# A change to a kernel

A Trainium2 kernel in raw Bass. Each change is traced through the code before it is run; then its result is given, and at the end why.

## The inputs

The reference program's inputs, by name, type and shape:

~~~text
dense_ctx: float32 [2048, 16]
ids: int32 [2048, 32]
tbl_0: float32 [12500, 256]
tbl_1: float32 [1000, 256]
tbl_2: float32 [1250, 256]
tbl_3: float32 [12500, 256]
tbl_4: float32 [1250, 256]
tbl_5: float32 [1250, 256]
tbl_6: float32 [1000, 256]
tbl_7: float32 [12500, 256]
tbl_8: float32 [12500, 256]
tbl_9: float32 [1250, 256]
tbl_10: float32 [1250, 256]
tbl_11: float32 [1250, 256]
tbl_12: float32 [1250, 256]
tbl_13: float32 [1250, 256]
tbl_14: float32 [1250, 256]
tbl_15: float32 [1250, 256]
tbl_16: float32 [1250, 256]
tbl_17: float32 [12500, 256]
tbl_18: float32 [1000, 256]
tbl_19: float32 [1250, 256]
tbl_20: float32 [12500, 256]
tbl_21: float32 [12500, 256]
tbl_22: float32 [1250, 256]
tbl_23: float32 [1000, 256]
tbl_24: float32 [1000, 256]
tbl_25: float32 [1000, 256]
tbl_26: float32 [1250, 256]
tbl_27: float32 [1250, 256]
tbl_28: float32 [1000, 256]
tbl_29: float32 [1250, 256]
tbl_30: float32 [1250, 256]
tbl_31: float32 [1000, 256]
W_top1: float32 [512, 512]
b_top1: float32 [512]
W_top2: float32 [512, 256]
b_top2: float32 [256]
W_top3: float32 [256, 1]
~~~

## The kernel

This version passes the check below.

~~~python
from contextlib import ExitStack
import concourse.bass as bass
from concourse import mybir
P = 128
F32 = mybir.dt.float32
F32R = mybir.dt.float32r
U32 = mybir.dt.uint32
ALU = mybir.AluOpType
ACT = mybir.ActivationFunctionType
N_FEAT = 32
DEPTH = 256
HALVES = DEPTH // P
N_DENSE = 16
QUADS = P // 4
GROUP = 4
GROUPS = QUADS // GROUP
PAIRS = N_FEAT // 2
SLOTS = 8
LOOKED = (1, 6, 18)
N_LOOK = len(LOOKED)
ROW_TILES = 8
K_TILES = 5
LATE = 24 * 16
CORNERS = LATE + 8 * 16
CORNER = 8 * 8
def pair_rows():
    def row(m, i):
        return i * (2 * N_FEAT - i - 1) // 2 + (m - i - 1) if i < m else -1
    rows = [row(m, i) for m in range(8, 32) for i in range(16)]
    rows += [row(m, i) for m in range(24, 32) for i in range(16, 32)]
    for corner in (0, 16):
        rows += [row(corner + m, corner + i) for m in range(8) for i in range(8)]
    n_pairs = N_FEAT * (N_FEAT - 1) // 2
    for c in range(N_DENSE):
        rows[CORNERS + CORNER * (c // 8) + c % 8] = n_pairs + c
    assert sorted(r for r in rows if r >= 0) == list(range(n_pairs + N_DENSE))
    return rows
def build(nc, ids, ids_looked, dense, tables, w1, b1, w2, b2, w3, y):
    batch = dense.shape[0]
    TILES = batch // P
    H1, H2 = w1.shape[2], w2.shape[1]
    M1, M2 = H1 // P, H2 // P
    ROWS = tables[LOOKED[0]].shape[0] // ROW_TILES
    assert all(tables[f].shape[0] == ROWS * ROW_TILES and ROWS <= P for f in LOOKED)
    with ExitStack() as ctx:
        def sb(name, shape, dt=F32):
            return ctx.enter_context(nc.sbuf_tensor(name, shape, dt))
        def ps(name, shape):
            return ctx.enter_context(nc.psum_tensor(name, shape, F32))
        def sem(name):
            return ctx.enter_context(nc.semaphore(name))
        ids_sb = [sb(f"ids_sb{k}", [P, N_FEAT], U32) for k in range(2)]
        X = sb("X", [P, N_FEAT, DEPTH])
        XT = [sb(f"XT{k}", [P, HALVES, P, N_FEAT]) for k in range(2)]
        table_hi = [sb(f"table_hi{n}", [P, ROW_TILES, DEPTH], F32R) for n in range(N_LOOK)]
        table_lo = [sb(f"table_lo{n}", [P, ROW_TILES, DEPTH], F32R) for n in range(N_LOOK)]
        stage = XT[1][:, :, :, :].rearrange("p h b f -> p (h b f)")[:, 0:N_LOOK * ROW_TILES * DEPTH].rearrange(
            "p (n r d) -> p n r d", n=N_LOOK, r=ROW_TILES)
        row_of = sb("row_of", [P, ROW_TILES])
        ids_all = [sb(f"ids_all{k}", [P, N_LOOK, P], mybir.dt.int32) for k in range(2)]
        onehot = [sb(f"onehot{k}", [P, ROW_TILES, P], F32R) for k in range(2)]
        Z = sb("Z", [P, N_FEAT, QUADS])
        T = sb("T", [P, N_FEAT, N_FEAT])
        C = sb("C", [P, K_TILES * P])
        TT = sb("TT", [P, K_TILES, P])
        h1 = sb("h1", [P, M1, P])
        h2 = sb("h2", [P, M2, P])
        y_sb = sb("y_sb", [1, batch])
        dense_sb = sb("dense_sb", [P, TILES, N_DENSE])
        w1_sb = sb("w1_sb", [P, K_TILES, H1])
        w2_sb = sb("w2_sb", [P, M1, H2])
        w3_sb = sb("w3_sb", [P, M2])
        b1_sb = sb("b1_sb", [P, M1])
        b2_sb = sb("b2_sb", [P, M2])
        ident = sb("ident", [P, P])
        xt_ps = [ps(f"xt_ps{k}", [P, 2, HALVES, P]) for k in range(2)]
        dots_ps = [ps(f"dots_ps{k}", [P, GROUP, P]) for k in range(2)]
        look_ps = [ps(f"look_ps{k}", [P, 2, DEPTH]) for k in range(2)]
        bank_a = ps("bank_a", [P, 4, P])
        bank_b = ps("bank_b", [P, 4, P])
        banks = [bank_a, bank_b]
        tables_landed = [sem(f"tables_landed{n}") for n in range(N_LOOK)]
        hi_ready = sem("hi_ready")
        lo_ready = sem("lo_ready")
        row_of_ready = sem("row_of_ready")
        ids_all_landed = [sem(f"ids_all_landed{k}") for k in range(2)]
        onehot_ready = sem("onehot_ready")
        looked_up = sem("looked_up")
        x_by_act = sem("x_by_act")
        ids_landed = [sem(f"ids_landed{k}") for k in range(2)]
        gathered = [sem(f"gathered{f}") for f in range(N_FEAT)]
        dense_landed = sem("dense_landed")
        w1_landed = sem("w1_landed")
        w2_landed = sem("w2_landed")
        small_landed = sem("small_landed")
        ident_zeroed = sem("ident_zeroed")
        ident_ready = sem("ident_ready")
        ids_waited = sem("ids_waited")
        slots_waited = sem("slots_waited")
        turned = sem("turned")
        xt_by_dve = sem("xt_by_dve")
        xt_by_act = sem("xt_by_act")
        dots_done = sem("dots_done")
        z_by_dve = sem("z_by_dve")
        z_by_act = sem("z_by_act")
        z_turned = sem("z_turned")
        c_by_act = sem("c_by_act")
        c_turned = sem("c_turned")
        banks_free = sem("banks_free")
        tt_by_dve = sem("tt_by_dve")
        tt_by_act = sem("tt_by_act")
        h1_summed = sem("h1_summed")
        h1_ready = sem("h1_ready")
        h2_summed = sem("h2_summed")
        h2_ready = sem("h2_ready")
        y_summed = sem("y_summed")
        y_stored = sem("y_stored")
        y_q = y_sb[:, :].rearrange("o (t q j) -> o t j q", q=QUADS, j=4)
        ids_rows = ids_looked.rearrange("(o n) (t b) -> t o n b", o=1, b=P).broadcast_to([TILES, P, N_LOOK, P])
        ids_tiles = ids.bitcast(U32).rearrange("(t p) f -> t p f", p=P)
        block = ctx.enter_context(nc.Block())
        @block.sync
        def _(sp):
            def load_ids(t, k):
                sp.dma_start(ids_sb[k][:, :], ids_tiles[t]).then_inc(ids_landed[k], 16)
                sp.dma_start(ids_all[k][:, :, :], ids_rows[t]).then_inc(ids_all_landed[k], 16)
            for t in range(2):
                load_ids(t, t)
            for n, f in enumerate(LOOKED):
                sp.dma_start(stage[0:ROWS, n], tables[f].rearrange("(r p) d -> p r d", p=ROWS)
                             ).then_inc(tables_landed[n], 16)
            dense_q = dense.rearrange("(t q j) c -> j q t c", j=4, q=QUADS)
            for j in range(4):
                sp.dma_start(dense_sb[32 * j:32 * j + 32, :, :], dense_q[j]).then_inc(dense_landed, 16)
            sp.dma_start(w1_sb[:, :, :], w1.rearrange("k p n -> p k n")).then_inc(w1_landed, 16)
            sp.dma_start(w2_sb[:, :, :], w2.rearrange("(k p) n -> p k n", p=P)).then_inc(w2_landed, 16)
            sp.dma_start(b1_sb[:, :], b1).then_inc(small_landed, 16)
            sp.dma_start(b2_sb[:, :], b2).then_inc(small_landed, 16)
            sp.dma_start(w3_sb[:, :], w3).then_inc(small_landed, 16)
            with sp.Fori(1, TILES // 2) as i:
                for k in range(2):
                    sp.wait_ge(turned, PAIRS * (2 * i + k - 1))
                    load_ids(2 * i + k, k)
            sp.wait_ge(banks_free, TILES + 1)
            sp.dma_start(y.rearrange("b o -> o b"), y_sb[:, :]).then_inc(y_stored, 16)
            sp.wait_ge(y_stored, 16)
        @block.gpsimd
        def _(pool):
            def gather_tile(t, k, first=False):
                pool.wait_ge(ids_landed[k], 8 * (t - k) + 16)
                pool.sem_inc(ids_waited, 1)
                for f in range(N_FEAT):
                    if not first and f % SLOTS == 0:
                        pool.wait_ge(turned, PAIRS * (t - 1) + (f + SLOTS) // 2)
                        pool.sem_inc(slots_waited, 1)
                    if f in LOOKED:
                        continue
                    pool.indirect_dma_start(
                        X[:, f, :], None, tables[f], bass.IndirectOffsetOnAxis(ids_sb[k][:, f:f + 1], 0)
                    ).then_inc(gathered[f], 16)
            pool.memset(ident[:, :], 0.0).then_inc(ident_zeroed, 1)
            pool.wait_ge(ident_zeroed, 1)
            pool.affine_select(out=ident[:, :], in_=ident[:, :], compare_op=ALU.not_equal, fill=1.0,
                               base=0, pattern=[[-1, P]], channel_multiplier=1).then_inc(ident_ready, 1)
            pool.iota(row_of[:, :], pattern=[[ROWS, ROW_TILES]], base=0, channel_multiplier=1,
                      allow_small_or_imprecise_dtypes=True).then_inc(row_of_ready, 1)
            gather_tile(0, 0, first=True)
            with pool.Fori(1, TILES // 2) as i:
                gather_tile(2 * i - 1, 1)
                gather_tile(2 * i, 0)
            gather_tile(TILES - 1, 1)
        @block.tensor
        def _(pe):
            def turn_pair(t, pair, first=False):
                if not (first and pair < 2):
                    pe.wait_ge((xt_by_dve, xt_by_act)[pair % 2], PAIRS // 2 * t + pair // 2)
                for e in range(2):
                    f = 2 * pair + e
                    if f in LOOKED:
                        pe.wait_ge(x_by_act, N_LOOK * t + LOOKED.index(f) + 1)
                    else:
                        pe.wait_ge(gathered[f], 16 * (t + 1))
                    for h in range(HALVES):
                        last = pe.transpose(xt_ps[pair % 2][:, e, h, :], X[:, f, h * P:(h + 1) * P], ident[:, :])
                last.then_inc(turned, 1)
            def look_up(t, k, n):
                at = N_LOOK * t + n
                b = (k + n) % 2
                pe.wait_ge(onehot_ready, at + 1)
                if not (k == 0 and n < 2 and type(t) is int and t == 0):
                    pe.wait_ge(x_by_act, at - 1)
                parts = [(part, r) for part in (table_hi[n], table_lo[n]) for r in range(ROW_TILES)]
                for part, r in parts:
                    last = pe.matmul(look_ps[b][:, 0, :], onehot[b][0:ROWS, r, :], part[0:ROWS, r, :],
                                     start=(part, r) == parts[0], stop=(part, r) == parts[-1])
                last.then_inc(looked_up, 1)
            def dots_group(u, k, g, first=False):
                if g == 0:
                    pe.wait_ge(xt_by_dve, PAIRS // 2 * (u + 1))
                    pe.wait_ge(xt_by_act, PAIRS // 2 * (u + 1))
                if not (first and g < 2):
                    pe.wait_ge(z_by_dve, GROUPS * u + g - 1)
                    pe.wait_ge(z_by_act, GROUPS * u + g - 1)
                for quad in range(GROUP):
                    for h in range(HALVES):
                        for c in range(2):
                            b = 4 * (GROUP * g + quad) + 2 * c
                            rows = XT[k][:, h, b:b + 2, :].rearrange("p j f -> p (j f)")
                            lanes = slice(64 * c, 64 * c + 64)
                            last = pe.matmul(dots_ps[g % 2][lanes, quad, lanes], rows, rows,
                                             start=(h == 0), stop=(h == HALVES - 1))
                last.then_inc(dots_done, 1)
            def turn_c(u):
                pe.wait_ge(c_by_act, u + 2)
                pe.wait_ge(banks_free, u + 1)
                for n in range(K_TILES):
                    out = bank_a[:, n, :] if n < 4 else bank_b[:, 0, :]
                    last = pe.transpose(out, C[:, n * P:(n + 1) * P], ident[:, :])
                last.then_inc(c_turned, 1)
            def layer1(u, chunks):
                for m in chunks:
                    if m == 0:
                        pe.wait_ge(tt_by_dve, u + 1)
                        pe.wait_ge(tt_by_act, u + 1)
                    if m >= 2:
                        pe.wait_ge(h1_ready, M1 * u + m - 1)
                    for k in range(K_TILES):
                        last = pe.matmul(banks[m % 2][:, m, :], w1_sb[:, k, m * P:(m + 1) * P], TT[:, k, :],
                                         start=(k == 0), stop=(k == K_TILES - 1))
                    last.then_inc(h1_summed, 1)
            def layer2(u):
                pe.wait_ge(h1_ready, M1 * (u + 1))
                for m in range(M2):
                    for k in range(M1):
                        last = pe.matmul(banks[m % 2][:, m, :], w2_sb[:, k, m * P:(m + 1) * P], h1[:, k, :],
                                         start=(k == 0), stop=(k == M1 - 1))
                    last.then_inc(h2_summed, 1)
            def layer3(u):
                pe.wait_ge(h2_ready, M2 * (u + 1))
                for k in range(M2):
                    last = pe.matmul(bank_a[0:1, 3, :], w3_sb[:, k:k + 1], h2[:, k, :],
                                     start=(k == 0), stop=(k == M2 - 1))
                last.then_inc(y_summed, 1)
            def layers_after(pair, u):
                if pair == 4:
                    turn_c(u)
                if pair in (6, 7, 8, 9):
                    layer1(u, [pair - 6])
                if pair == 12:
                    layer2(u)
                if pair == 14:
                    layer3(u)
            def tile_step(t, k, dots=True, layered=True, look=True):
                for pair in range(PAIRS):
                    turn_pair(t, pair, not dots)
                    if dots and pair % 2 == 1:
                        dots_group(t - 1, 1 - k, pair // 2, not layered)
                    if layered:
                        layers_after(pair, t - 2)
                    if look and pair in (3, 7, 11):
                        look_up(t + 1, 1 - k, pair // 4)
            pe.sem_inc(c_turned, 1)
            pe.wait_ge(ident_ready, 1)
            pe.wait_ge(lo_ready, N_LOOK)
            pe.wait_ge(hi_ready, N_LOOK)
            for n in range(N_LOOK):
                look_up(0, 0, n)
            tile_step(0, 0, dots=False, layered=False)
            tile_step(1, 1, layered=False)
            pe.wait_ge(w1_landed, 16)
            pe.wait_ge(w2_landed, 16)
            pe.wait_ge(small_landed, 48)
            with pe.Fori(1, TILES // 2 - 1) as i:
                tile_step(2 * i, 0)
                tile_step(2 * i + 1, 1)
            tile_step(TILES - 2, 0)
            tile_step(TILES - 1, 1, look=False)
            for pair in range(PAIRS):
                if pair % 2 == 1:
                    dots_group(TILES - 1, 1, pair // 2)
                layers_after(pair, TILES - 2)
            turn_c(TILES - 1)
            layer1(TILES - 1, range(M1))
            layer2(TILES - 1)
            layer3(TILES - 1)
        def copy_dots(engine_copy, g, j):
            lanes = slice(32 * j, 32 * j + 32)
            src = dots_ps[g % 2][lanes, :, 32 * j:32 * j + 32]
            dst = Z[lanes, :, g * GROUP:(g + 1) * GROUP].rearrange("p m q -> p q m")
            return engine_copy(dst, src)
        def copy_turned(engine_copy, k, pair):
            dst = XT[k][:, :, :, 2 * pair:2 * pair + 2].rearrange("p h b e -> p e h b")
            return engine_copy(dst, xt_ps[pair % 2][:, :, :, :])
        @block.vector
        def _(dve):
            def copy(dst, src):
                return dve.tensor_copy(dst, src)
            def even_pair(t, k, pair, early=False):
                dve.wait_ge(turned, PAIRS * t + pair + 1)
                if pair == 0 and not early:
                    dve.wait_ge(dots_done, GROUPS * (t - 1))
                copy_turned(copy, k, pair).then_inc(xt_by_dve, 1)
            def dots_group(u, g, first=False):
                dve.wait_ge(dots_done, GROUPS * u + g + 1)
                if g == 0 and not first:
                    dve.wait_ge(z_turned, u)
                copy_dots(copy, g, 0)
                copy_dots(copy, g, 1).then_inc(z_by_dve, 1)
            def turn_z(u):
                dve.wait_ge(z_by_dve, GROUPS * (u + 1))
                dve.wait_ge(z_by_act, GROUPS * (u + 1))
                dve.wait_ge(c_by_act, u + 1)
                dve.transpose(T[:, :, :], Z[:, :, :]).then_inc(z_turned, 1)
            def operand(u):
                dve.wait_ge(c_turned, u + 2)
                dve.tensor_copy(TT[:, 0:4, :], bank_a[:, :, :]).then_inc(tt_by_dve, 1)
            def make_onehot(t, k, n):
                at = N_LOOK * t + n
                if n == 0:
                    dve.wait_ge(ids_all_landed[k], 8 * (t - k) + 16)
                if not (k == 0 and n < 2 and type(t) is int and t == 0):
                    dve.wait_ge(looked_up, at - 1)
                dve.tensor_tensor(onehot[(k + n) % 2][:, :, :],
                                  ids_all[k][:, n:n + 1, :].broadcast_to([P, ROW_TILES, P]),
                                  row_of[:, :].rearrange("p (r o) -> p r o", o=1).broadcast_to([P, ROW_TILES, P]),
                                  ALU.is_equal).then_inc(onehot_ready, 1)
            def tile_step(t, k, dots=True, layered=True, look=True):
                for pair in range(0, PAIRS, 2):
                    even_pair(t, k, pair, not layered)
                    if look and pair in (0, 4, 8):
                        make_onehot(t + 1, 1 - k, pair // 4)
                    if layered and pair == 0:
                        turn_z(t - 2)
                    if layered and pair == 4:
                        operand(t - 2)
                    if dots:
                        dots_group(t - 1, pair // 2, not layered)
            for n in range(N_LOOK):
                dve.wait_ge(hi_ready, n + 1)
                dve.tensor_tensor(table_lo[n][0:ROWS], stage[0:ROWS, n], table_hi[n][0:ROWS].bitcast(F32),
                                  ALU.subtract).then_inc(lo_ready, 1)
            dve.wait_ge(row_of_ready, 1)
            for n in range(N_LOOK):
                make_onehot(0, 0, n)
            tile_step(0, 0, dots=False, layered=False)
            dve.wait_ge(lo_ready, N_LOOK)
            tile_step(1, 1, layered=False)
            with dve.Fori(1, TILES // 2 - 1) as i:
                tile_step(2 * i, 0)
                tile_step(2 * i + 1, 1)
            tile_step(TILES - 2, 0)
            tile_step(TILES - 1, 1, look=False)
            turn_z(TILES - 2)
            for g in range(GROUPS):
                dots_group(TILES - 1, g)
                if g == 2:
                    operand(TILES - 2)
            turn_z(TILES - 1)
            operand(TILES - 1)
        @block.scalar
        def _(act):
            def copy(dst, src):
                return act.activation(dst, src, ACT.Copy)
            def odd_pair(t, k, pair, early=False):
                act.wait_ge(turned, PAIRS * t + pair + 1)
                if pair == 1 and not early:
                    act.wait_ge(dots_done, GROUPS * (t - 1))
                copy_turned(copy, k, pair).then_inc(xt_by_act, 1)
            def dots_group(u, g, first=False):
                act.wait_ge(dots_done, GROUPS * u + g + 1)
                if g == 0 and not first:
                    act.wait_ge(z_turned, u)
                copy_dots(copy, g, 2)
                copy_dots(copy, g, 3).then_inc(z_by_act, 1)
            def pick(u):
                corners = C[:, CORNERS:].rearrange("p (a m i) -> p a m i", a=2, i=8)
                act.wait_ge(c_turned, u + 1)
                copy(corners[:, :, 0, :], dense_sb[:, u, :].rearrange("p (a c) -> p a c", a=2))
                act.wait_ge(z_turned, u + 1)
                copy(C[:, 0:LATE].rearrange("p (m i) -> p m i", i=16), T[:, 8:32, 0:16])
                copy(C[:, LATE:CORNERS].rearrange("p (m i) -> p m i", i=16), T[:, 24:32, 16:32])
                copy(corners[:, 0, 1:8, :], T[:, 1:8, 0:8])
                copy(corners[:, 1, 1:8, :], T[:, 17:24, 16:24]).then_inc(c_by_act, 1)
            def operand(u):
                act.wait_ge(c_turned, u + 2)
                copy(TT[:, 4, :], bank_b[:, 0, :]).then_inc(tt_by_act, 1)
            def relu1(u, chunks):
                for m in chunks:
                    act.wait_ge(h1_summed, M1 * u + m + 1)
                    act.activation(h1[:, m, :], banks[m % 2][:, m, :], ACT.Relu, bias=b1_sb[:, m:m + 1]).then_inc(h1_ready, 1)
            def relu2(u):
                for m in range(M2):
                    act.wait_ge(h2_summed, M2 * u + m + 1)
                    act.activation(h2[:, m, :], banks[m % 2][:, m, :], ACT.Relu, bias=b2_sb[:, m:m + 1]).then_inc(h2_ready, 1)
            def out(u):
                act.wait_ge(y_summed, u + 1)
                copy(y_q[:, u, :, :], bank_a[0:1, 3, :].rearrange("o (j q) -> o j q", j=4)).then_inc(banks_free, 1)
            def layers_after(pair, u):
                if pair == 1:
                    pick(u)
                if pair == 5:
                    operand(u)
                if pair == 7:
                    relu1(u, [0])
                if pair == 9:
                    relu1(u, [1, 2])
                if pair == 11:
                    relu1(u, [3])
                if pair == 13:
                    relu2(u)
                if pair == 15:
                    out(u)
            def store_looked(t, k, n):
                act.wait_ge(looked_up, N_LOOK * t + n + 1)
                copy(X[:, LOOKED[n], :], look_ps[(k + n) % 2][:, 0, :]).then_inc(x_by_act, 1)
            def tile_step(t, k, dots=True, layered=True, look=True):
                for pair in range(1, PAIRS, 2):
                    odd_pair(t, k, pair, not layered)
                    if layered:
                        layers_after(pair, t - 2)
                    if look and pair in (5, 9, 13):
                        store_looked(t + 1, 1 - k, pair // 4 - 1)
                    if dots:
                        dots_group(t - 1, pair // 2, not layered)
            act.sem_inc(banks_free, 1)
            act.sem_inc(c_by_act, 1)
            for n in range(N_LOOK):
                act.wait_ge(tables_landed[n], 16)
                copy(table_hi[n][0:ROWS], stage[0:ROWS, n]).then_inc(hi_ready, 1)
            for n in range(N_LOOK):
                store_looked(0, 0, n)
            tile_step(0, 0, dots=False, layered=False)
            act.wait_ge(lo_ready, N_LOOK)
            tile_step(1, 1, layered=False)
            act.wait_ge(dense_landed, 64)
            act.wait_ge(small_landed, 48)
            with act.Fori(1, TILES // 2 - 1) as i:
                tile_step(2 * i, 0)
                tile_step(2 * i + 1, 1)
            tile_step(TILES - 2, 0)
            tile_step(TILES - 1, 1, look=False)
            for pair in range(1, PAIRS, 2):
                layers_after(pair, TILES - 2)
                dots_group(TILES - 1, pair // 2)
            pick(TILES - 1)
            operand(TILES - 1)
            relu1(TILES - 1, range(M1))
            relu2(TILES - 1)
            out(TILES - 1)
def kernel(**inputs):
    import numpy as np
    import concourse.bacc as bacc
    from concourse.bass_utils import run_bass_kernel_spmd
    nc = bacc.Bacc("TRN2", target_bir_lowering=False, num_devices=1)
    arrays = {}
    def given(name, a):
        a = np.ascontiguousarray(a)
        arrays[name] = a
        return nc.dram_tensor(name, a.shape, mybir.dt.from_np(a.dtype), kind="ExternalInput").ap()
    w_top1 = np.asarray(inputs["W_top1"])
    w1 = np.zeros((K_TILES * P, w_top1.shape[1]), w_top1.dtype)
    rows = np.array(pair_rows())
    w1[rows >= 0] = w_top1[rows[rows >= 0]]
    ids = given("ids", inputs["ids"])
    ids_looked = given("ids_looked", np.asarray(inputs["ids"])[:, list(LOOKED)].T)
    dense = given("dense_ctx", inputs["dense_ctx"])
    tables = [given(f"tbl_{f}", inputs[f"tbl_{f}"]) for f in range(N_FEAT)]
    w1 = given("w1", w1.reshape(K_TILES, P, -1))
    b1 = given("b1", np.asarray(inputs["b_top1"]).reshape(-1, P).T)
    w2 = given("w2", inputs["W_top2"])
    b2 = given("b2", np.asarray(inputs["b_top2"]).reshape(-1, P).T)
    w3 = given("w3", np.asarray(inputs["W_top3"]).reshape(-1, P).T)
    y = nc.dram_tensor("y", (dense.shape[0], 1), F32, kind="ExternalOutput").ap()
    build(nc, ids, ids_looked, dense, tables, w1, b1, w2, b2, w3, y)
    result = run_bass_kernel_spmd(nc, [arrays], core_ids=[0])
    return result.results[0]["y"]
~~~

## The check

Each version is built for the chip and then run in the instruction-level simulator with its race detector on. The run must end, and the outputs must be finite and agree with the reference within bounds. A version can fail by a data race, a semaphore race, a deadlock, NaN or inf, wrong values, a read of memory that it has not written, or a refusal by the build. The simulator fills memory that was never written with NaN and refuses most reads of bytes that still belong to an earlier tile. The race detector takes semaphore waits and drains, with what follows from them, as order. Queue order serves between TensorE's matmuls and transposes, except in the row-tile case below; on another engine it does not order a compute instruction's write after an earlier compute instruction's read, whatever the distance. It also counts as data races, when nothing orders them, two engines on one PSUM bank and 32-partition quadrant, reads included; two matmuls from different row tiles of one tiling mode into one bank and quadrant; and two Pool instructions in which different Q7 cores both read or both write the same 16 partitions, the cores being counted from each operand's start partition. A wait on an engine's compute instruction covers its earlier compute instructions. Most reads of SBUF or PSUM bytes last written under another tensor's name are refused, padding included.

## Change 1, to the kernel above

~~~diff
--- before.py
+++ after.py
@@ -15,14 +15,33 @@
 GROUP = 4
 GROUPS = QUADS // GROUP
 PAIRS = N_FEAT // 2
-SLOTS = 8
-LOOKED = (1, 6, 18)
+LOOKED = (1, 6, 18, 23)
 N_LOOK = len(LOOKED)
+LOOK_PAIR = tuple(PAIRS * (n + 1) // N_LOOK - 1 for n in range(N_LOOK))
+GATHERED = tuple(f for f in range(N_FEAT) if f not in LOOKED)
+N_GATHER = len(GATHERED)
+SLOTS = N_GATHER // 2 if N_GATHER % 2 == 0 else N_GATHER // 3
+ROUNDS = N_GATHER // SLOTS
+assert SLOTS * ROUNDS == N_GATHER
 ROW_TILES = 8
 K_TILES = 5
 LATE = 24 * 16
 CORNERS = LATE + 8 * 16
 CORNER = 8 * 8
+def feature_pairs():
+    pairs, ends, gathered = [], [], 0
+    for pair in range(PAIRS):
+        both = []
+        for e in range(2):
+            if e == 1 and pair in LOOK_PAIR:
+                n = LOOK_PAIR.index(pair)
+                both.append((LOOKED[n], ("looked", n)))
+            else:
+                both.append((GATHERED[gathered], ("gathered", gathered)))
+                gathered += 1
+        pairs.append(sorted(both))
+        ends.append(gathered)
+    return pairs, ends
 def pair_rows():
     def row(m, i):
         return i * (2 * N_FEAT - i - 1) // 2 + (m - i - 1) if i < m else -1
@@ -35,12 +54,31 @@
         rows[CORNERS + CORNER * (c // 8) + c % 8] = n_pairs + c
     assert sorted(r for r in rows if r >= 0) == list(range(n_pairs + N_DENSE))
     return rows
+def look_ahead(look, pairs, t, k, first, last):
+    for n in range(N_LOOK):
+        if LOOK_PAIR[n] in pairs:
+            if n + 2 < N_LOOK:
+                look(t, k, n + 2, first)
+            elif not last:
+                look(t + 1, 1 - k, n + 2 - N_LOOK, False)
+def steps_after(pair, t, last, dots_after, layers_after):
+    if not last:
+        dots_after(pair, t - 1)
+        layers_after(pair, t - 2)
+    elif pair < PAIRS // 2:
+        for p in (2 * pair, 2 * pair + 1):
+            dots_after(p, t - 1)
+            layers_after(p, t - 2)
+    else:
+        for p in (2 * pair - PAIRS, 2 * pair - PAIRS + 1):
+            layers_after(p, t - 1)
 def build(nc, ids, ids_looked, dense, tables, w1, b1, w2, b2, w3, y):
     batch = dense.shape[0]
     TILES = batch // P
     H1, H2 = w1.shape[2], w2.shape[1]
     M1, M2 = H1 // P, H2 // P
     ROWS = tables[LOOKED[0]].shape[0] // ROW_TILES
+    feature_pair, ends = feature_pairs()
     assert all(tables[f].shape[0] == ROWS * ROW_TILES and ROWS <= P for f in LOOKED)
     with ExitStack() as ctx:
         def sb(name, shape, dt=F32):
@@ -50,12 +88,15 @@
         def sem(name):
             return ctx.enter_context(nc.semaphore(name))
         ids_sb = [sb(f"ids_sb{k}", [P, N_FEAT], U32) for k in range(2)]
-        X = sb("X", [P, N_FEAT, DEPTH])
+        X = sb("X", [P, SLOTS, DEPTH])
+        XL = sb("XL", [P, 2, DEPTH])
         XT = [sb(f"XT{k}", [P, HALVES, P, N_FEAT]) for k in range(2)]
         table_hi = [sb(f"table_hi{n}", [P, ROW_TILES, DEPTH], F32R) for n in range(N_LOOK)]
         table_lo = [sb(f"table_lo{n}", [P, ROW_TILES, DEPTH], F32R) for n in range(N_LOOK)]
-        stage = XT[1][:, :, :, :].rearrange("p h b f -> p (h b f)")[:, 0:N_LOOK * ROW_TILES * DEPTH].rearrange(
-            "p (n r d) -> p n r d", n=N_LOOK, r=ROW_TILES)
+        stage = []
+        for xt in reversed(XT):
+            wide = xt[:, :, :, :].rearrange("p h b f -> p (h b f)").rearrange("p (n r d) -> p n r d", r=ROW_TILES, d=DEPTH)
+            stage += [wide[:, n] for n in range(wide.shape[1])]
         row_of = sb("row_of", [P, ROW_TILES])
         ids_all = [sb(f"ids_all{k}", [P, N_LOOK, P], mybir.dt.int32) for k in range(2)]
         onehot = [sb(f"onehot{k}", [P, ROW_TILES, P], F32R) for k in range(2)]
@@ -65,7 +106,7 @@
         TT = sb("TT", [P, K_TILES, P])
         h1 = sb("h1", [P, M1, P])
         h2 = sb("h2", [P, M2, P])
-        y_sb = sb("y_sb", [1, batch])
+        y_sb = sb("y_sb", [1, P])
         dense_sb = sb("dense_sb", [P, TILES, N_DENSE])
         w1_sb = sb("w1_sb", [P, K_TILES, H1])
         w2_sb = sb("w2_sb", [P, M1, H2])
@@ -88,7 +129,7 @@
         looked_up = sem("looked_up")
         x_by_act = sem("x_by_act")
         ids_landed = [sem(f"ids_landed{k}") for k in range(2)]
-        gathered = [sem(f"gathered{f}") for f in range(N_FEAT)]
+        gathered = [sem(f"gathered{n}") for n in range(SLOTS)]
         dense_landed = sem("dense_landed")
         w1_landed = sem("w1_landed")
         w2_landed = sem("w2_landed")
@@ -115,7 +156,8 @@
         h2_ready = sem("h2_ready")
         y_summed = sem("y_summed")
         y_stored = sem("y_stored")
-        y_q = y_sb[:, :].rearrange("o (t q j) -> o t j q", q=QUADS, j=4)
+        y_q = y_sb[:, :].rearrange("o (q j) -> o j q", q=QUADS, j=4)
+        y_tiles = y.rearrange("(t b) o -> t o b", b=P)
         ids_rows = ids_looked.rearrange("(o n) (t b) -> t o n b", o=1, b=P).broadcast_to([TILES, P, N_LOOK, P])
         ids_tiles = ids.bitcast(U32).rearrange("(t p) f -> t p f", p=P)
         block = ctx.enter_context(nc.Block())
@@ -124,10 +166,11 @@
             def load_ids(t, k):
                 sp.dma_start(ids_sb[k][:, :], ids_tiles[t]).then_inc(ids_landed[k], 16)
                 sp.dma_start(ids_all[k][:, :, :], ids_rows[t]).then_inc(ids_all_landed[k], 16)
+            sp.sem_inc(y_stored, 16)
             for t in range(2):
                 load_ids(t, t)
             for n, f in enumerate(LOOKED):
-                sp.dma_start(stage[0:ROWS, n], tables[f].rearrange("(r p) d -> p r d", p=ROWS)
+                sp.dma_start(stage[n][0:ROWS], tables[f].rearrange("(r p) d -> p r d", p=ROWS)
                              ).then_inc(tables_landed[n], 16)
             dense_q = dense.rearrange("(t q j) c -> j q t c", j=4, q=QUADS)
             for j in range(4):
@@ -137,27 +180,35 @@
             sp.dma_start(b1_sb[:, :], b1).then_inc(small_landed, 16)
             sp.dma_start(b2_sb[:, :], b2).then_inc(small_landed, 16)
             sp.dma_start(w3_sb[:, :], w3).then_inc(small_landed, 16)
-            with sp.Fori(1, TILES // 2) as i:
+            def next_ids(t, k):
+                sp.wait_ge(turned, PAIRS * (t - 1))
+                load_ids(t, k)
+            def store_y(u):
+                sp.wait_ge(banks_free, u + 2)
+                sp.dma_start(y_tiles[u], y_sb[:, :]).then_inc(y_stored, 16)
+            for t in (2, 3):
+                next_ids(t, t % 2)
+            with sp.Fori(2, TILES // 2) as i:
                 for k in range(2):
-                    sp.wait_ge(turned, PAIRS * (2 * i + k - 1))
-                    load_ids(2 * i + k, k)
-            sp.wait_ge(banks_free, TILES + 1)
-            sp.dma_start(y.rearrange("b o -> o b"), y_sb[:, :]).then_inc(y_stored, 16)
-            sp.wait_ge(y_stored, 16)
+                    next_ids(2 * i + k, k)
+                    store_y(2 * i + k - 4)
+            for u in range(TILES - 4, TILES):
+                store_y(u)
+            sp.wait_ge(y_stored, 16 * (TILES + 1))
         @block.gpsimd
         def _(pool):
             def gather_tile(t, k, first=False):
                 pool.wait_ge(ids_landed[k], 8 * (t - k) + 16)
                 pool.sem_inc(ids_waited, 1)
-                for f in range(N_FEAT):
-                    if not first and f % SLOTS == 0:
-                        pool.wait_ge(turned, PAIRS * (t - 1) + (f + SLOTS) // 2)
+                for g, f in enumerate(GATHERED):
+                    if g % 2 == 0 and not (first and g < SLOTS):
+                        before = min(g + 1, N_GATHER - 1) - SLOTS
+                        pair = next(p for p in range(PAIRS) if ends[p] > before % N_GATHER)
+                        pool.wait_ge(turned, PAIRS * (t if before >= 0 else t - 1) + pair + 1)
                         pool.sem_inc(slots_waited, 1)
-                    if f in LOOKED:
-                        continue
                     pool.indirect_dma_start(
-                        X[:, f, :], None, tables[f], bass.IndirectOffsetOnAxis(ids_sb[k][:, f:f + 1], 0)
-                    ).then_inc(gathered[f], 16)
+                        X[:, g % SLOTS, :], None, tables[f], bass.IndirectOffsetOnAxis(ids_sb[k][:, f:f + 1], 0)
+                    ).then_inc(gathered[g % SLOTS], 16)
             pool.memset(ident[:, :], 0.0).then_inc(ident_zeroed, 1)
             pool.wait_ge(ident_zeroed, 1)
             pool.affine_select(out=ident[:, :], in_=ident[:, :], compare_op=ALU.not_equal, fill=1.0,
@@ -171,23 +222,24 @@
             gather_tile(TILES - 1, 1)
         @block.tensor
         def _(pe):
-            def turn_pair(t, pair, first=False):
+            def turn_pair(t, k, pair, first=False):
                 if not (first and pair < 2):
                     pe.wait_ge((xt_by_dve, xt_by_act)[pair % 2], PAIRS // 2 * t + pair // 2)
-                for e in range(2):
-                    f = 2 * pair + e
-                    if f in LOOKED:
-                        pe.wait_ge(x_by_act, N_LOOK * t + LOOKED.index(f) + 1)
+                for e, (f, (source, n)) in enumerate(feature_pair[pair]):
+                    if source == "looked":
+                        pe.wait_ge(x_by_act, N_LOOK * t + n + 1)
+                        rows = XL[:, (N_LOOK * k + n) % 2, :]
                     else:
-                        pe.wait_ge(gathered[f], 16 * (t + 1))
+                        pe.wait_ge(gathered[n % SLOTS], 16 * (ROUNDS * t + n // SLOTS + 1))
+                        rows = X[:, n % SLOTS, :]
                     for h in range(HALVES):
-                        last = pe.transpose(xt_ps[pair % 2][:, e, h, :], X[:, f, h * P:(h + 1) * P], ident[:, :])
+                        last = pe.transpose(xt_ps[pair % 2][:, e, h, :], rows[:, h * P:(h + 1) * P], ident[:, :])
                 last.then_inc(turned, 1)
-            def look_up(t, k, n):
+            def look_up(t, k, n, first=False):
                 at = N_LOOK * t + n
-                b = (k + n) % 2
+                b = (N_LOOK * k + n) % 2
                 pe.wait_ge(onehot_ready, at + 1)
-                if not (k == 0 and n < 2 and type(t) is int and t == 0):
+                if not (first and n < 2):
                     pe.wait_ge(x_by_act, at - 1)
                 parts = [(part, r) for part in (table_hi[n], table_lo[n]) for r in range(ROW_TILES)]
                 for part, r in parts:
@@ -250,21 +302,23 @@
                     layer2(u)
                 if pair == 14:
                     layer3(u)
-            def tile_step(t, k, dots=True, layered=True, look=True):
+            def tile_step(t, k, dots=True, layered=True, last=False):
+                def dots_after(pair, u):
+                    if dots and pair % 2 == 1:
+                        dots_group(u, 1 - k, pair // 2, not layered)
+                def layers(pair, u):
+                    if layered:
+                        layers_after(pair, u)
                 for pair in range(PAIRS):
-                    turn_pair(t, pair, not dots)
-                    if dots and pair % 2 == 1:
-                        dots_group(t - 1, 1 - k, pair // 2, not layered)
-                    if layered:
-                        layers_after(pair, t - 2)
-                    if look and pair in (3, 7, 11):
-                        look_up(t + 1, 1 - k, pair // 4)
+                    turn_pair(t, k, pair, not dots)
+                    steps_after(pair, t, last, dots_after, layers)
+                    look_ahead(look_up, (pair,), t, k, not dots, last)
             pe.sem_inc(c_turned, 1)
             pe.wait_ge(ident_ready, 1)
             pe.wait_ge(lo_ready, N_LOOK)
             pe.wait_ge(hi_ready, N_LOOK)
-            for n in range(N_LOOK):
-                look_up(0, 0, n)
+            for n in range(2):
+                look_up(0, 0, n, first=True)
             tile_step(0, 0, dots=False, layered=False)
             tile_step(1, 1, layered=False)
             pe.wait_ge(w1_landed, 16)
@@ -274,11 +328,9 @@
                 tile_step(2 * i, 0)
                 tile_step(2 * i + 1, 1)
             tile_step(TILES - 2, 0)
-            tile_step(TILES - 1, 1, look=False)
-            for pair in range(PAIRS):
-                if pair % 2 == 1:
-                    dots_group(TILES - 1, 1, pair // 2)
-                layers_after(pair, TILES - 2)
+            tile_step(TILES - 1, 1, last=True)
+            for g in range(GROUPS):
+                dots_group(TILES - 1, 1, g)
             turn_c(TILES - 1)
             layer1(TILES - 1, range(M1))
             layer2(TILES - 1)
@@ -289,7 +341,8 @@
             dst = Z[lanes, :, g * GROUP:(g + 1) * GROUP].rearrange("p m q -> p q m")
             return engine_copy(dst, src)
         def copy_turned(engine_copy, k, pair):
-            dst = XT[k][:, :, :, 2 * pair:2 * pair + 2].rearrange("p h b e -> p e h b")
+            (f0, _), (f1, _) = feature_pair[pair]
+            dst = XT[k][:, :, :, f0:f1 + 1:f1 - f0].rearrange("p h b e -> p e h b")
             return engine_copy(dst, xt_ps[pair % 2][:, :, :, :])
         @block.vector
         def _(dve):
@@ -314,47 +367,47 @@
             def operand(u):
                 dve.wait_ge(c_turned, u + 2)
                 dve.tensor_copy(TT[:, 0:4, :], bank_a[:, :, :]).then_inc(tt_by_dve, 1)
-            def make_onehot(t, k, n):
+            def make_onehot(t, k, n, first=False):
                 at = N_LOOK * t + n
                 if n == 0:
                     dve.wait_ge(ids_all_landed[k], 8 * (t - k) + 16)
-                if not (k == 0 and n < 2 and type(t) is int and t == 0):
+                if not (first and n < 2):
                     dve.wait_ge(looked_up, at - 1)
-                dve.tensor_tensor(onehot[(k + n) % 2][:, :, :],
+                dve.tensor_tensor(onehot[(N_LOOK * k + n) % 2][:, :, :],
                                   ids_all[k][:, n:n + 1, :].broadcast_to([P, ROW_TILES, P]),
                                   row_of[:, :].rearrange("p (r o) -> p r o", o=1).broadcast_to([P, ROW_TILES, P]),
                                   ALU.is_equal).then_inc(onehot_ready, 1)
-            def tile_step(t, k, dots=True, layered=True, look=True):
+            def tile_step(t, k, dots=True, layered=True, last=False):
+                def dots_after(pair, u):
+                    if dots and pair % 2 == 0:
+                        dots_group(u, pair // 2, not layered)
+                def layers_after(pair, u):
+                    if layered and pair == 0:
+                        turn_z(u)
+                    if layered and pair == 4:
+                        operand(u)
                 for pair in range(0, PAIRS, 2):
                     even_pair(t, k, pair, not layered)
-                    if look and pair in (0, 4, 8):
-                        make_onehot(t + 1, 1 - k, pair // 4)
-                    if layered and pair == 0:
-                        turn_z(t - 2)
-                    if layered and pair == 4:
-                        operand(t - 2)
-                    if dots:
-                        dots_group(t - 1, pair // 2, not layered)
+                    look_ahead(make_onehot, (pair, pair + 1), t, k, not dots, last)
+                    for p in (pair, pair + 1):
+                        steps_after(p, t, last, dots_after, layers_after)
             for n in range(N_LOOK):
                 dve.wait_ge(hi_ready, n + 1)
-                dve.tensor_tensor(table_lo[n][0:ROWS], stage[0:ROWS, n], table_hi[n][0:ROWS].bitcast(F32),
+                dve.tensor_tensor(table_lo[n][0:ROWS], stage[n][0:ROWS], table_hi[n][0:ROWS].bitcast(F32),
                                   ALU.subtract).then_inc(lo_ready, 1)
+            dve.wait_ge(lo_ready, N_LOOK)
             dve.wait_ge(row_of_ready, 1)
-            for n in range(N_LOOK):
-                make_onehot(0, 0, n)
+            for n in range(2):
+                make_onehot(0, 0, n, first=True)
             tile_step(0, 0, dots=False, layered=False)
-            dve.wait_ge(lo_ready, N_LOOK)
             tile_step(1, 1, layered=False)
             with dve.Fori(1, TILES // 2 - 1) as i:
                 tile_step(2 * i, 0)
                 tile_step(2 * i + 1, 1)
             tile_step(TILES - 2, 0)
-            tile_step(TILES - 1, 1, look=False)
-            turn_z(TILES - 2)
+            tile_step(TILES - 1, 1, last=True)
             for g in range(GROUPS):
                 dots_group(TILES - 1, g)
-                if g == 2:
-                    operand(TILES - 2)
             turn_z(TILES - 1)
             operand(TILES - 1)
         @block.scalar
@@ -394,43 +447,46 @@
                     act.activation(h2[:, m, :], banks[m % 2][:, m, :], ACT.Relu, bias=b2_sb[:, m:m + 1]).then_inc(h2_ready, 1)
             def out(u):
                 act.wait_ge(y_summed, u + 1)
-                copy(y_q[:, u, :, :], bank_a[0:1, 3, :].rearrange("o (j q) -> o j q", j=4)).then_inc(banks_free, 1)
+                act.wait_ge(y_stored, 16 * (u + 1))
+                copy(y_q, bank_a[0:1, 3, :].rearrange("o (j q) -> o j q", j=4)).then_inc(banks_free, 1)
             def layers_after(pair, u):
                 if pair == 1:
                     pick(u)
                 if pair == 5:
                     operand(u)
                 if pair == 7:
-                    relu1(u, [0])
+                    relu1(u, [0, 1])
                 if pair == 9:
-                    relu1(u, [1, 2])
-                if pair == 11:
-                    relu1(u, [3])
+                    relu1(u, [2, 3])
                 if pair == 13:
                     relu2(u)
                 if pair == 15:
                     out(u)
-            def store_looked(t, k, n):
+            def store_looked(t, k, n, first=False):
                 act.wait_ge(looked_up, N_LOOK * t + n + 1)
-                copy(X[:, LOOKED[n], :], look_ps[(k + n) % 2][:, 0, :]).then_inc(x_by_act, 1)
-            def tile_step(t, k, dots=True, layered=True, look=True):
+                b = (N_LOOK * k + n) % 2
+                copy(XL[:, b, :], look_ps[b][:, 0, :]).then_inc(x_by_act, 1)
+            def tile_step(t, k, dots=True, layered=True, last=False):
+                def dots_after(pair, u):
+                    if dots and pair % 2 == 1:
+                        dots_group(u, pair // 2, not layered)
+                def layers(pair, u):
+                    if layered:
+                        layers_after(pair, u)
                 for pair in range(1, PAIRS, 2):
                     odd_pair(t, k, pair, not layered)
-                    if layered:
-                        layers_after(pair, t - 2)
-                    if look and pair in (5, 9, 13):
-                        store_looked(t + 1, 1 - k, pair // 4 - 1)
-                    if dots:
-                        dots_group(t - 1, pair // 2, not layered)
+                    for p in (pair - 1, pair):
+                        steps_after(p, t, last, dots_after, layers)
+                    look_ahead(store_looked, (pair - 1, pair), t, k, not dots, last)
             act.sem_inc(banks_free, 1)
             act.sem_inc(c_by_act, 1)
             for n in range(N_LOOK):
                 act.wait_ge(tables_landed[n], 16)
-                copy(table_hi[n][0:ROWS], stage[0:ROWS, n]).then_inc(hi_ready, 1)
-            for n in range(N_LOOK):
+                copy(table_hi[n][0:ROWS], stage[n][0:ROWS]).then_inc(hi_ready, 1)
+            act.wait_ge(lo_ready, N_LOOK)
+            for n in range(2):
                 store_looked(0, 0, n)
             tile_step(0, 0, dots=False, layered=False)
-            act.wait_ge(lo_ready, N_LOOK)
             tile_step(1, 1, layered=False)
             act.wait_ge(dense_landed, 64)
             act.wait_ge(small_landed, 48)
@@ -438,10 +494,9 @@
                 tile_step(2 * i, 0)
                 tile_step(2 * i + 1, 1)
             tile_step(TILES - 2, 0)
-            tile_step(TILES - 1, 1, look=False)
-            for pair in range(1, PAIRS, 2):
-                layers_after(pair, TILES - 2)
-                dots_group(TILES - 1, pair // 2)
+            tile_step(TILES - 1, 1, last=True)
+            for g in range(GROUPS):
+                dots_group(TILES - 1, g)
             pick(TILES - 1)
             operand(TILES - 1)
             relu1(TILES - 1, range(M1))
~~~

### Trace

1. The hunks, in order.
- Constants: `LOOKED` gains 23, so `N_LOOK` = 4, `LOOK_PAIR` = (3, 7, 11, 15), `N_GATHER` = 28, `SLOTS` = 14, `ROUNDS` = 2.
- `feature_pairs`: new feature-to-pair map, with `ends`.
- `look_ahead` and `steps_after`: shared schedules for look-ups, dots and layers.
- Buffers: `X` becomes [P, 14, 256], `XL` [P, 2, 256] is new, `stage` is a list of views, `y_sb` is [1, 128], `gathered` has 14 semaphores.
- SP: `y_stored` is preset to 16, `next_ids` and `store_y` per tile.
- Pool: `gather_tile` reuses slots twice per tile.
- PE: `turn_pair`, `look_up` and `tile_step` use the new map and schedules; the tail is shorter.
- DVE: the strided `copy_turned`, `make_onehot`, `tile_step`, the moved `lo_ready` wait and the tail.
- ACT: `out` waits on `y_stored`, `relu1` chunks move, `store_looked` writes `XL`, and `tile_step` and the tail change.

2. The pair map. `ends` is 2, 4, 6, 7, 9, 11, 13, 14, 16, 18, 20, 21, 23, 25, 27, 28. The pairs with a looked feature are (1, 8), (6, 15), (18, 24) and (23, 31). The slice `f0:f1 + 1:f1 - f0` gives exactly two columns in each case, for example 23:32:8 gives 23 and 31. PE walks the same sorted pair, so `e` agrees with the column.

3. Do slots get overwritten too soon? For g = 0, `before` = -13, modulo 28 is 15, which lies in pair 8, so the wait is `turned` ≥ 16(t-1)+9. For g = 12 it is gathered 27, pair 15. For g = 14, `before` = 1, pair 0, so the wait is 16t+1. For g = 26, `before` = 13, pair 7, giving 16t+8. Each wait covers both slots g and g+1. The next DMA on `gathered[g % 14]` is issued only after PE passed the earlier wait, so the counts 16(2t+1) and 16(2t+2) each belong to one DMA. There is no cycle in tile 0 either: gathers 0 to 13 go out unhindered, and pair 0 needs only the first two.

4. The staging area. `XT[1]` holds 2·128·32 = 8192 elements per partition, four pieces of 8·256 = 2048. All four tables land there. DVE waits on `hi_ready` 1 to 4 and then on `lo_ready` 4, and ACT waits on `lo_ready` 4 before any turned copy. Both therefore overwrite `XT[1]` only after its readers. The names match, since `stage` is a view of `XT`.

5. Space. `X` plus `XL` drops from 32768 to 16384 bytes per partition, the tables add 16384, `ids_all` adds 1024, and `y_sb` goes from 4·batch to 512. The net is 1536 − 4·batch bytes, a shrinkage for any batch of at least 512. PSUM tensors are unchanged: eight banks.

6. Look-up buffers. (4k+n)%2 = n%2, which agrees with the parity of `at`. At pair 3 PE transposes looked 0 from `XL[:, 0]`, then issues `look_up(t, k, 2)`, whose `looked_up` increment is awaited by the ACT store into `XL[:, 0]`. PE's order makes that cover the transposes. The looked 1, 2 and 3 cases follow at pairs 7, 11 and 15. `make_onehot` waits on `looked_up` ≥ at−1, the last user of its buffer. In tile 0, n = 0 and 1 are made before the step and n = 2 waits for `looked_up` ≥ 1, which is met.

7. The output path. `store_y(u)` waits on `banks_free` ≥ u+2, reached by `out(u)`. `out(u)` waits on `y_stored` ≥ 16(u+1): the preset meets it for u = 0, store u−1 meets it afterwards. Only one store is in flight. The DMA page of the Trainium skill says a DMA's semaphore must be 0 at first DMA use, and here `sp.sem_inc(y_stored, 16)` precedes the first store. Does that end the run? The Trainium skill does not say what follows from a nonzero start. The count arithmetic closes, so this stays a minor doubt.

8. SP progress. At t = 4 it waits for `turned` ≥ 48 and then for `banks_free` ≥ 2, both products of tile step 2. Ids for tile 5 come after that and are first needed late in tile step 4. This closes provided tile step 2 completes.

9. The schedule inside `steps_after`, for PE. In a non-last tile it calls `dots_after(pair, t - 1)` and then `layers_after(pair, t - 2)`, the order PE had before. PE's `layer1` with m = 2 at pair 8 needs `h1_ready` ≥ 4u+1. ACT supplies it from `relu1(u, [0, 1])` at pair 7, whose second wait is met by PE at pair 7. No cycle there.

10. The same helper on ACT. The order at pair 1 used to be `pick` then `dots_group`; now it is `dots_group(t-1, 0)` then `pick(t-2)`. That group waits on `z_turned` ≥ t−1, and `pick(t-2)` also waits on `z_turned` ≥ t−1. Both need DVE's `turn_z(t-2)`, so the swap adds no dependence on `z_turned` by itself on ACT.

11. The same helper on DVE. Its old step ran `turn_z(t - 2)` at pair 0 and only then `dots_group(t - 1, 0)`. Is that order kept? In the new step, `steps_after(0, t, ...)` first calls `dots_after(0, t-1)`, hence `dots_group(t-1, 0, not layered)`, and only afterwards `layers_after(0, t-2)`, hence `turn_z(t-2)`.

Trip t = 1 passes: `layered` is False, so `first` is True and the `z_turned` wait is skipped.

Trip t = 2, the first layered step: `even_pair(2, 0, 0)` waits for `turned` ≥ 33 and `dots_done` ≥ 8, both reachable. Then `dots_group(1, 0, False)` waits for `dots_done` ≥ 9 and next meets `if g == 0 and not first: dve.wait_ge(z_turned, u)` with u = 1. The value of `z_turned` is 0.

12. Can anything else raise `z_turned`? The only increment is `dve.transpose(T[:, :, :], Z[:, :, :]).then_inc(z_turned, 1)` in `turn_z`. The presets are `c_turned`, `banks_free`, `c_by_act` and `y_stored`; none is `z_turned`. `turn_z(0)` stands after the blocked wait in DVE's own in-order stream. DVE waits for itself.

13. The consequences. ACT halts in `dots_group(1, 0)` on `z_turned` ≥ 1. PE runs out of DVE copies of even pairs and stops, then Pool and SP stop on `turned`. The last-tile branch has the same dots-before-layers order, but is never reached.

14. Does something fail earlier? Tiles 0 and 1 use the buffers of steps 3, 4 and 6, each closed by a wait, and the new operands are slices of SBUF on engines that may use them. The `y_stored` preset is only a doubt and its DMA is never reached. The self-wait on `z_turned` occurs on every schedule at tile 2, so the forecast is that the run never ends.

Verdict before the run: it deadlocks (chance of passing: 2 in 100).

### Result

The version deadlocked.

~~~text
DeadlockException: Deadlock detected!
simulate(): machine quiescent with 9 timeline(s) still parked — deadlock:
  Core 0: DVE waits for an instruction of its own.
  The program has branches, so an instruction said to be still to come may never run.
  Core 0: DVE is stuck at I-3156 (TensorCopy, kernel.py:350): z_turned (Sem142) is 0 and must be >= 1. DVE I-3161 (StreamTranspose, kernel.py:366) would add 1, but comes 3 instructions after this wait, on the same engine; 5 more instructions would add to it.
  Core 0: PE is stuck at I-1322 (EventSemaphore, just before kernel.py:246): onehot_ready (Sem109) is 10 and must be >= 11. DVE I-3171 (TensorTensor, kernel.py:376) would add 1, but comes 7 instructions after I-3156, where DVE is stuck; 13 more instructions would add to it.
  Core 0: ACT is stuck at I-3618 (Activation, kernel.py:416): z_turned (Sem142) is 0 and must be >= 1. DVE I-3161 (StreamTranspose, kernel.py:366) would add 1, but comes 3 instructions after I-3156, where DVE is stuck; 5 more instructions would add to it.
  Core 0: SP is stuck at I-4133 (FusedRegOps, just before kernel.py:167): turned (Sem136) is 36 and must be >= 48. PE I-1247 (Matmult, kernel.py:236) adds 1 on each pass of its loop, and PE is stuck in that loop at I-1322; 63 more instructions would a
~~~

## Trying a fix

Step 11 found it: DVE's `dots_group(1, 0)` waits for `z_turned` >= 1 at 0, three instructions before its own StreamTranspose. A repair must restore layers before dots; swapping both pairs of calls in `steps_after` also mends its last-tile branch.

~~~diff
--- before.py
+++ after.py
@@ -64,10 +64,10 @@
 def steps_after(pair, t, last, dots_after, layers_after):
     if not last:
+        layers_after(pair, t - 2)
         dots_after(pair, t - 1)
-        layers_after(pair, t - 2)
     elif pair < PAIRS // 2:
         for p in (2 * pair, 2 * pair + 1):
+            layers_after(p, t - 2)
             dots_after(p, t - 1)
-            layers_after(p, t - 2)
     else:
         for p in (2 * pair - PAIRS, 2 * pair - PAIRS + 1):
~~~

`turn_z(t - 2)` now raises `z_turned` before DVE waits on it, in both branches. ACT regains its old order. PE newly runs `layer1` before its dots at pairs 7 and 9; the `h1_ready` counts it needs come from the preceding ACT chunk, so no cycle appears. Waits in the compressed last tile also close on paper. The main remaining risk is the never-exercised output path with its preset `y_stored`. Chance of passing: 88 in 100.

The patched version passed the check.

The run confirms that the swap removes DVE's self-wait in both branches and that the waits of `store_y` are met under the check; the patched version was not run on a chip. It cures the fault, and the change keeps its buffers and its shared schedules, apart from the order of these two calls. "A repair must restore layers before dots" is too wide: PE ran dots first before the change, and the fault asks only for DVE's order to move. No version that moves DVE's calls alone was run.

## Why change 1 failed

The rule comes from the code and the message: an engine cannot pass a wait whose only increment it issues later. Before the change DVE's own `tile_step` kept to it, running `turn_z(t - 2)` before `dots_group(t - 1, ...)`. The PSUM page of the Trainium skill calls the VectorE queue strict FIFO, and the hang page names unsatisfiable waits as a cause of hangs. A chip would hang too (not run).

The trace in hindsight. The forecast of a deadlock was right. Steps 11 and 12 decided it, with the right wait, value and sole increment. Step 13 is false where it says "PE runs out of DVE copies of even pairs". `even_pair(2, 0, 0)` had raised `xt_by_dve` to 17, enough for pair 2, and PE turned pairs 0 to 3, giving `turned` = 36. It then stopped in `look_up(2, 0, 2)`, which needs `onehot_ready` ≥ 11. DVE had made 2 + 4 + 4 = 10, the value in the message. Pair 4 was never tried. ACT's stop on `z_turned` and SP's on `turned` ≥ 48 match the message. Step 7 left the `y_stored` preset as a doubt; the patched version keeps it and passes, so the check accepts it, while the chip stays not run.

To carry over. When per-engine step sequences are merged into one shared helper, compare each engine's old call order with the new one, and for each wait that no guard skips, in every branch, check that its count can be reached without an increment that the same engine issues later.
